# A change to a kernel

A Trainium2 kernel in raw Bass. Each change is traced through the code before it is run; then its result is given, and at the end why.

## The inputs

The reference program's inputs, by name, type and shape:

~~~text
x: float32 [256, 512]
src: int32 [4096]
dst: int32 [4096]
edge_weight: float32 [4096]
L0_gnn_weight: float32 [512, 512]
L0_gnn_bias: float32 [512]
L0_mix_Wq: float32 [512, 512]
L0_mix_bq: float32 [512]
L0_mix_Wk: float32 [512, 512]
L0_mix_bk: float32 [512]
L0_mix_Wv: float32 [512, 512]
L0_mix_bv: float32 [512]
L0_mix_Wp: float32 [512, 512]
L0_mix_bp: float32 [512]
L0_ffn_r_w1: float32 [512, 128]
L0_ffn_r_b1: float32 [128]
L0_ffn_r_w2: float32 [128, 3]
L0_ffn_r_b2: float32 [3]
L0_ffn_wq0: float32 [512, 512]
L0_ffn_wk0: float32 [512, 512]
L0_ffn_wv0: float32 [512, 512]
L0_ffn_wo0: float32 [512, 512]
L0_ffn_wq1: float32 [512, 512]
L0_ffn_wk1: float32 [512, 256]
L0_ffn_wv1: float32 [512, 256]
L0_ffn_wo1: float32 [512, 512]
L0_ffn_wq2: float32 [512, 512]
L0_ffn_wk2: float32 [512, 64]
L0_ffn_wv2: float32 [512, 64]
L0_ffn_wo2: float32 [512, 512]
L1_gnn_Wm: float32 [512, 256]
L1_gnn_bm: float32 [256]
L1_gnn_W1: float32 [512, 128]
L1_gnn_b1: float32 [128]
L1_gnn_gamma: float32 [128]
L1_gnn_beta: float32 [128]
L1_gnn_W2: float32 [128, 512]
L1_gnn_b2: float32 [512]
L1_mix_Wq: float32 [512, 512]
L1_mix_Wk: float32 [512, 512]
L1_mix_Wv: float32 [512, 512]
L1_mix_Wo: float32 [512, 512]
L1_mix_omega_q: float32 [64, 64]
L1_mix_omega_k: float32 [64, 64]
L1_ffn_router_w1: float32 [128, 512]
L1_ffn_router_b1: float32 [128]
L1_ffn_router_w2: float32 [8, 128]
L1_ffn_router_b2: float32 [8]
L1_ffn_norm_s_w: float32 [512]
L1_ffn_norm_s_b: float32 [512]
L1_ffn_norm_t_w: float32 [512]
L1_ffn_norm_t_b: float32 [512]
L1_ffn_sp_in_w: float32 [4, 1536, 512]
L1_ffn_sp_in_b: float32 [4, 1536]
L1_ffn_sp_out_w: float32 [4, 512, 512]
L1_ffn_sp_out_b: float32 [4, 512]
L1_ffn_tq_w: float32 [4, 512, 512]
L1_ffn_tq_b: float32 [4, 512]
L1_ffn_tk_w: float32 [4, 512, 512]
L1_ffn_tk_b: float32 [4, 512]
L1_ffn_tv_w: float32 [4, 512, 512]
L1_ffn_tv_b: float32 [4, 512]
L1_ffn_tp_w: float32 [4, 512, 512]
L1_ffn_tp_b: float32 [4, 512]
L1_ffn_cross_in_w: float32 [1536, 512]
L1_ffn_cross_in_b: float32 [1536]
L1_ffn_cross_out_w: float32 [512, 512]
L1_ffn_cross_out_b: float32 [512]
L1_ffn_norm_mlp_w: float32 [512]
L1_ffn_norm_mlp_b: float32 [512]
L1_ffn_mlp_w1: float32 [2048, 512]
L1_ffn_mlp_b1: float32 [2048]
L1_ffn_mlp_w2: float32 [512, 2048]
L1_ffn_mlp_b2: float32 [512]
~~~

## The kernel

This version passes the check below. Parts that the changes do not touch are left out, as marked.

~~~python
from contextlib import ExitStack
import numpy as np
import concourse.bass as bass
from concourse import mybir
ALU = mybir.AluOpType
ACT = mybir.ActivationFunctionType
AX = mybir.AxisListType
F32 = mybir.dt.float32
BF16 = mybir.dt.bfloat16
I32 = mybir.dt.int32
F32R = mybir.dt.float32r
P = 128
N = 256
D = 512
H = 8
NT = N // P
DC = D // P
# ... lines 18 to 29 left out
SCALE = 0.125
# ... lines 31 to 58 left out
        if 0 <= i - 2 < H:
            out.append(f"{a}.t{i - 2}")
    return out
def both(*names):
    return [f"{n}.{t}" for n in names for t in range(2)]
JOBS = (both("xT0", "mix_v", "mix_k", "mix_q", "gnn") + ["mix.ks", "mix.kv", "mix.den"]
# ... lines 65 to 71 stand in the diff
        + attention_jobs("sp") + ["tm_k.1"] + both("tm_v", "sp.oT") + attention_jobs("tm")
        + both("cr_q", "tm.oT", "tm_o", "cr_k", "cr_v") + attention_jobs("cr")
        + both("cr.oT", "cr_o", "xT4") + [f"up.{j}" for j in range(FC // 2)] + both("down"))
# ... lines 75 to 80 stand in the diff
            "graph_out": "g.out.1", "sp_v": "sp_v.1", "tm_v": "tm_v.1", "cr_v": "cr_v.1", "cr_o": "cr_o.1",
            "down": "down.1"}
FIRST_CONSTS, IOTA_CONST, ALL_CONSTS = 3, 4, 16
LOW_ON_VECTOR = [4 * WEIGHTS.index(w) + c for w in ("mix_v", "mix_q", "ffn_q", "sp_q") for c in (1, 3)]
LOW_ON_POOL = [k for k in range(4 * len(WEIGHTS)) if k not in LOW_ON_VECTOR]
HIGH = both("xT0", "mix.oT", "xT1", "ffn.oT", "xT2", "g.msg", "per.oT", "sp.oT", "tm.oT", "cr.oT")
LN_IN0, LN_FFN, LN_IN1, LN_GRAPH, LN_X3, LN_Z, LN_MLP = range(7)
def build(nc, x, edges, gate, cols, rows, router_rows, routers, omegas, weights, ffn_w, sp_w, tm_w,
          sp_cols, tm_cols, sp_row, tm_row, out):
    with ExitStack() as ctx:
        def sb(name, shape, dt=F32):
            return ctx.enter_context(nc.sbuf_tensor(name, shape, dt))
        def sem(name):
            return ctx.enter_context(nc.semaphore(name))
# ... lines 95 to 99 left out
        XN = sb("XN", [P, NT, D])
        ZN = sb("ZN", [P, NT, D])
        XT = [sb(f"XT{i}", [P, DC, N], F32R) for i in range(2)]
        XT2 = [sb(f"XT2{i}", [P, DC, N], F32R) for i in range(2)]
        OT = [sb(f"OT{i}", [P, DC, N], F32R) for i in range(2)]
        zT = [sb(f"zT{i}", [P, N], F32R) for i in range(2)]
        Q = sb("Q", [P, DC, N])
        K = sb("K", [P, DC, N])
        V = sb("V", [P, NT, D])
        O = sb("O", [P, NT, D])
# ... lines 110 to 115 stand in the diff
        KV = sb("KV", [P, HP, P])
        KS = sb("KS", [P, HP, 2])
        att = sb("att", [P, NT, N])
        attT = sb("attT", [P, NT, N])
        ident = sb("ident", [P, P])
        ident16 = sb("ident16", [P, P], BF16)
# ... lines 122 to 127 left out
        scol = sb("scol", [P, 3 * DC])
# ... lines 129 to 174 left out
        msg = XT2
        SP, TM = XT, XT2
# ... lines 177 to 179 left out
        gf = [Q[:, 0:2, :], Q[:, 2:4, :], K[:, 0:2, :], K[:, 2:4, :]]
        banks = [ctx.enter_context(nc.psum_tensor(f"bank{i}", [P, 512], F32)) for i in range(8)]
        acc = banks[6:8]
        raw_loaded = [sem(f"raw_loaded{i}") for i in range(RAW)]
        high_done = sem("high_done")
        low_done = [sem("low_by_pool"), sem("low_by_vector")]
        high_taken = sem("high_taken")
# ... lines 187 to 192 stand in the diff
        acc_full, acc_read = sem("acc_full"), sem("acc_read")
        x_loaded = [sem(f"x_loaded{t}") for t in range(NT)]
        edges_loaded, params_loaded = sem("edges_loaded"), sem("params_loaded")
        scol_loaded, tcol_loaded = sem("scol_loaded"), sem("tcol_loaded")
        consts = sem("consts")
        gate_max, gate_all, gate_neg, gate_exp = sem("gate_max"), sem("gate_all"), sem("gate_neg"), sem("gate_exp")
        hots_src, hots_dst, hots_weighted = sem("hots_src"), sem("hots_dst"), sem("hots_weighted")
        hots_plain, hots_scaled = sem("hots_plain"), sem("hots_scaled")
        hots_used, counts_full, sums_full = sem("hots_used"), sem("counts_full"), sem("sums_full")
        dst_ready, sq_ready, row_sum, pool_read = sem("dst_ready"), sem("sq_ready"), sem("row_sum"), sem("pool_read")
        ln_var, ln_rstd, ln_out = sem("ln_var"), sem("ln_rstd"), sem("ln_out")
        biases_added = sem("biases_added")
        deg_ready, dinv_ready = sem("deg_ready"), sem("dinv_ready")
        adj_ready, att_ready = sem("adj_ready"), sem("att_ready")
        phi_in, phi_exp, phi_ready = sem("phi_in"), sem("phi_exp"), sem("phi_ready")
        score_max = sem("score_max")
        logit_max, logit_exp, route_ready = sem("logit_max"), sem("logit_exp"), sem("route_ready")
        out_ready, out_stored = sem("out_ready"), sem("out_stored")
        dve_step = sem("dve_step")
        def bank(job):
            return banks[TURN[job][1]]
        def filled(eng, job):
            eng.wait_ge(full[TURN[job][1]], TURN[job][0] + 1)
        def stored(eng, job):
            eng.wait_ge(read[TURN[job][1]], TURN[job][0] + 1)
        def full_of(job):
            return full[TURN[job][1]]
        def read_of(job):
            return read[TURN[job][1]]
        def quarter(w, c):
            return 4 * WEIGHTS.index(w) + c
        def low_ready(eng, k):
            if k in LOW_ON_VECTOR:
                eng.wait_ge(low_done[1], LOW_ON_VECTOR.index(k) + 1)
            else:
                eng.wait_ge(low_done[0], LOW_ON_POOL.index(k) + 1)
# ... lines 229 to 231 left out
        def high_out(eng, job):
            eng.wait_ge(high_taken, HIGH.index(job) + 1)
# ... lines 234 to 244 left out
        def column(name, i=0):
            return col[:, COLS[name][0] + i:COLS[name][0] + i + 1]
        def token(t):
            return slice(t * P, (t + 1) * P)
        block = ctx.enter_context(nc.Block())
        @block.sync
        def _(sp):
            sp.dma_start(edge_i[:, :, :], edges).then_inc(edges_loaded, 16)
            sp.dma_start(ew[:, 0, :], gate).then_inc(edges_loaded, 16)
            for t in range(NT):
                sp.dma_start(X[:, t, :], x[t * P:(t + 1) * P, :]).then_inc(x_loaded[t], 16)
            index = {}
            def load_row(name):
# ... lines 258 to 267 left out
                sp.dma_start(row(name), src.partition_broadcast(P)).then_inc(row_loaded[i % ROWS], 16)
            def load_weight(w):
                family, part = (w.split("_") + [""])[:2]
                for c in range(DC):
                    k = quarter(w, c)
                    if k >= RAW:
                        sp.wait_ge(high_done, k - RAW + 1)
# ... lines 275 to 281 left out
                    sp.dma_start(wraw[:, k % RAW, :], src).then_inc(raw_loaded[k % RAW], 16)
            for w in WEIGHTS:
                if w == "ffn_q":
                    sp.wait_ge(route_ready, 1)
                    index["ffn"] = nc.sync.value_load(ridx[0:1, 0:1], min_val=0, max_val=K0 - 1)
                if w == "sp_q":
                    sp.wait_ge(route_ready, 2)
# ... lines 289 to 299 left out
                if w == "mix_v":
                    sp.dma_start(col[:, :], cols).then_inc(params_loaded, 16)
                if w == "mix_p":
                    sp.dma_start(router_w[:, :, :], routers).then_inc(params_loaded, 16)
# ... lines 304 to 314 left out
        def _(pe):
            mm, transpose = nc.tensor.matmul, nc.tensor.transpose
            def take(job):
                turn, b = TURN[job]
                if turn:
                    pe.wait_ge(read[b], turn)
                return banks[b]
            def three(out, lhs, rhs, first, last):
                mm(out, lhs[0], rhs[0], start=first, stop=False)
                mm(out, lhs[0], rhs[1], start=False, stop=False)
                return mm(out, lhs[1], rhs[0], start=False, stop=last)
# ... lines 326 to 350 left out
            def turn_tile(prefix, src, n, t):
                pe.wait_ge(ln_out, 2 * n + t + 1)
                ps = take(f"{prefix}.{t}")
                for c in range(DC):
                    last = transpose(ps[:, token(c)], src[:, t, token(c)], ident[:, :])
                last.then_inc(full_of(f"{prefix}.{t}"), 1)
            def to_features(prefix, src, n):
                for t in range(NT):
                    turn_tile(prefix, src, n, t)
            def per_token(w, src, t, turned=None):
                if turned:
                    high_out(pe, f"{turned}.{t}")
                ps = take(f"{w}.{t}")
                with_high(ps, w, src, t)
                if turned:
                    stored(pe, f"{turned}.{t}")
                with_low(ps, w, src, t)
# ... lines 368 to 404 left out
            def per_feature(w, src, j, job=None):
                ps = take(job or f"{w}.{j % 2}")
                features_with_high(ps, w, src, j, range(DC), True)
                features_with_low(ps, w, src, j, range(DC)).then_inc(full_of(job or f"{w}.{j % 2}"), 1)
            def fresh_features(w, jobs, src, high, low):
                pss = [take(job) for job in jobs]
                for i in range(2):
                    high(i)
                    for j in range(2):
                        features_with_high(pss[j], w, src, j, (2 * i, 2 * i + 1), i == 0)
                for i in range(2):
                    low(i)
                    if i == 0:
                        for j in range(2):
                            features_with_low(pss[j], w, src, j, (0, 1))
                for j in range(2):
                    features_with_low(pss[j], w, src, j, (2, 3)).then_inc(full_of(jobs[j]), 1)
            def two_chunks(prefix, src, n):
                pss = [take(f"{prefix}.{j}") for j in range(2)]
                for t in range(NT):
                    pe.wait_ge(ln_out, 2 * n + t + 1)
                    for j in range(2):
                        for f in range(2):
                            at = f * N + t * P
                            last = transpose(pss[j][:, at:at + P], src[:, t, token(2 * j + f)], ident[:, :])
                        if t == NT - 1:
                            last.then_inc(full_of(f"{prefix}.{j}"), 1)
# ... lines 432 to 472 left out
            def linear_sums(name, kphi, v, first):
# ... lines 474 to 478 left out
                last.then_inc(full_of(f"{name}.ks"), 1)
# ... lines 480 to 484 left out
                last.then_inc(full_of(f"{name}.kv"), 1)
            def linear_products(name, qphi, first):
# ... lines 487 to 489 left out
                for t in range(NT):
                    for p in range(HP):
                        at = t * H + 2 * p
                        last = mm(ps[:, at:at + 2], qphi[:, p, token(t)], KS[:, p, :], start=True, stop=True)
                last.then_inc(full_of(f"{name}.den"), 1)
                stored(pe, f"{name}.kv")
                for t in range(NT):
# ... lines 497 to 499 left out
                    last.then_inc(full_of(f"{name}.num.{t}"), 1)
            def heads_to_features(name):
                for t in range(NT):
                    if name in ATTENTIONS:
                        pe.wait_ge(acc_read, 1 + 2 * ATTENTIONS.index(name) + t + 1)
                    else:
                        stored(pe, f"{name}.num.{t}")
                    ps = take(f"{name}.oT.{t}")
                    for c in range(DC):
                        last = transpose(ps[:, token(c)], O[:, t, token(c)], ident[:, :])
                    last.then_inc(full_of(f"{name}.oT.{t}"), 1)
            def router_hidden(n):
# ... lines 512 to 516 left out
                last.then_inc(full_of(f"r{n}.hid"), 1)
            def router_logits(n):
                stored(pe, f"r{n}.hid")
                ps = take(f"r{n}.out")
                a, b = COLS[f"r{n}_w2"]
                mm(ps[0:1, 0:b - a], hid_c[:, :], col[:, a:b], start=True, stop=True)\
                    .then_inc(full_of(f"r{n}.out"), 1)
            def attention(name):
# ... lines 525 to 534 stand in the diff
                        last = mm(ps[:, t * N:t * N + keys], q[:, token(t)], k[:, 0:keys], start=True, stop=True)
                        if causal:
                            last = mm(ps[:, t * N + keys - P:t * N + keys], ident16[:, :], mask16[:, :], start=False,
                                      stop=True, skip_group_check=True)
                    last.then_inc(full_of(f"{name}.s{h}"), 1)
                def turn_probs(h):
# ... lines 541 to 544 left out
                    last.then_inc(full_of(f"{name}.t{h}"), 1)
# ... lines 546 to 603 left out
            def turn_table(job, table):
# ... lines 605 to 608 left out
                last.then_inc(full_of(job), 1)
            pe.wait_ge(acc_read, 1)
            turn_table("cntT", cnt)
            for t in range(NT):
# ... lines 613 to 619 left out
                last.then_inc(full_of(f"adj.{t}"), 1)
# ... lines 621 to 632 left out
            for j in range(2):
                per_feature("ffn_k", XT, j)
            pe.wait_ge(att_ready, 1)
            turn_table("attT", att)
            for t in range(NT):
                per_token("ffn_v", XT, t)
            attention("ffn")
# ... lines 640 to 660 stand in the diff
            stored(pe, "g.feat")
            stored(pe, "attT")
            for i, table in enumerate((attT, att)):
                ps = take(f"g.msg.{i}")
                for f in range(2):
                    for u in range(NT):
# ... lines 667 to 674 stand in the diff
            for t in range(NT):
                for c in range(DC):
                    last = three(ps[:, token(t)], of(msg, slice(None), c, token(t)), graph_w(DC * N + c * HID, HID),
                                 c == 0, c == DC - 1)
            last.then_inc(full_of("g.hid"), 1)
            for j in range(2):
# ... lines 681 to 685 left out
            last.then_inc(full_of("g.zT"), 1)
            for j in range(2):
                stored(pe, f"per_k.{j}")
            for job, lhs in (("kf", K), ("kn", ksq)):
                for t in range(NT):
# ... lines 691 to 694 left out
                    last.then_inc(full_of(f"per.{job}.{t}"), 1)
            pe.wait_ge(split_low, 1)
            for t in range(NT):
                ps = take(f"g.out.{t}")
                three(ps[:, :], of(zT, slice(None), token(t)), graph_w(DC * (N + HID), D), True, True)\
                    .then_inc(full_of(f"g.out.{t}"), 1)
            for j in range(2):
                stored(pe, f"per_q.{j}")
            for job, rhs in (("qf", Q), ("qn", qsq)):
                for j in range(2):
# ... lines 705 to 708 left out
                    last.then_inc(full_of(f"per.{job}.{j}"), 1)
# ... lines 710 to 720 left out
            pe.wait_ge(split_high, 2)
            for _ in both_halves("sp_q", XT):
                pe.wait_ge(split_low, 3)
            for j in range(2):
                per_feature("sp_k", XT, j)
            for t in range(NT):
                per_token("sp_v", XT, t)
            attention("sp")
            per_feature("tm_k", XT2, 1)
            for t in range(NT):
# ... lines 731 to 743 stand in the diff
                per_token("cr_v", TM, t)
            attention("cr")
            heads_to_features("cr")
            for t in range(NT):
                per_token("cr_o", OT, t, "cr.oT")
            two_chunks("xT4", ZN, LN_MLP)
            fresh_features("up_0", ["up.0", "up.1"], XT, lambda i: pe.wait_ge(split_high, 9 + i),
# ... lines 751 to 753 left out
            for t in range(NT):
# ... lines 755 to 762 left out
                last.then_inc(full_of(f"down.{t}"), 1)
        @block.vector
        def _(dve):
# ... lines 766 to 775 left out
            def ln_stats(n, t, src, width=D):
                link(v.bn_stats(bn[:, t, :], src[:, t, 0:width]))
                link(v.bn_aggr(mv[:, t, :], bn[:, t, :]))
                v.tensor_scalar(ve[:, t:t + 1], mv[:, t, 1:2], EPS, None, ALU.add).then_inc(ln_var, 1)
            def ln_apply(n, t, src, dst, width=D):
                dve.wait_ge(ln_rstd, 2 * n + t + 1)
                v.tensor_scalar(dst[:, t, 0:width], src[:, t, 0:width], mv[:, t, 0:1], rstd[:, t:t + 1],
                                ALU.subtract, ALU.mult).then_inc(ln_out, 1)
# ... lines 784 to 800 left out
            def weight_low(w):
                for c in range(DC):
                    k = quarter(w, c)
                    if k in LOW_ON_VECTOR:
                        dve.wait_ge(high_done, k + 1)
                        hi, lo = parts(k)
                        v.tensor_tensor(lo, wraw[:, k % RAW, :], hi.bitcast(F32), ALU.subtract).then_inc(low_done[1], 1)
            def turned_low(prefix, pair, t):
                job = f"{prefix}.{t}"
                high_out(dve, job)
                v.tensor_tensor(pair[1][:, :, token(t)], bank(job)[:, :].rearrange("p (c n) -> p c n", c=DC),
                                pair[0][:, :, token(t)].bitcast(F32), ALU.subtract).then_inc(read_of(job), 1)
            def chunks(ap, j):
                return ap[:, 2 * j:2 * j + 2, :]
            def by_chunk(job):
                return bank(job)[:, :].rearrange("p (c n) -> p c n", c=2)
            def add_row(job, dst, name):
                filled(dve, job)
                v.tensor_tensor(dst, bank(job)[:, :], row_there(name), ALU.add).then_inc(read_of(job), 1)
# ... lines 820 to 822 left out
            def elu_out(u, dst):
                dve.wait_ge(phi_exp, u + 1)
                v.scalar_tensor_tensor(dst, PR[:, u, :], 0.0, PT[:, u, :], ALU.max, ALU.add).then_inc(phi_ready, 1)
            def diagonals(name):
# ... lines 827 to 830 left out
                last.then_inc(read_of(f"{name}.ks"), 1)
# ... lines 832 to 835 left out
                last.then_inc(read_of(f"{name}.kv"), 1)
            def by_head(ap):
                return ap.rearrange("p (h d) -> p h d", h=H)
            def linear_out(name):
                filled(dve, f"{name}.den")
                v.reciprocal(den[:, :, :].rearrange("p t h -> p (t h)"), bank(f"{name}.den")[:, 0:NT * H])\
                    .then_inc(read_of(f"{name}.den"), 1)
                stored(dve, f"{name}.den")
                for t in range(NT):
                    job = f"{name}.num.{t}"
                    filled(dve, job)
                    v.tensor_tensor(by_head(O[:, t, :]), by_head(bank(job)[:, :]),
                                    den[:, t, :].unsqueeze(2).broadcast_to([P, H, 64]), ALU.mult)\
                        .then_inc(read_of(job), 1)
# ... lines 850 to 853 left out
            def pooled():
                v.tensor_tensor(pool_c[:, :], pool_t[:, 0, :], pool_t[:, 1, :], ALU.add).then_inc(pool_read, 1)
            def route(n, k, groups):
                w = k * groups
                a, b = (0, K0) if n == 0 else (K0, K0 + 2 * K1)
                lg, pr, hit, at = r[:, 0:w], r[:, 8:8 + w], r[:, 16:16 + w], r[:, 24:24 + groups]
                grouped = lambda ap: ap.rearrange("p (g k) -> p g k", g=groups)
                filled(dve, f"r{n}.out")
                v.tensor_tensor(lg, bank(f"r{n}.out")[0:1, 0:w], rrow[:, a:b], ALU.add).then_inc(read_of(f"r{n}.out"), 1)
# ... lines 863 to 875 left out
                v.tensor_scalar(ridx[:, 2 * n:2 * n + groups], at, 1.0, -1.0, ALU.max, ALU.add).then_inc(route_ready, 1)
            def spatial_low():
                for j in range(2):
                    job = f"sp_o.{j}"
                    dve.wait_ge(split_high, 5 + j)
                    for f in range(2):
                        c = 2 * j + f
                        last = v.scalar_tensor_tensor(SP[1][:, c, :], bank(job)[:, f * N:(f + 1) * N],
                                                      scol[:, 2 * DC + c:2 * DC + c + 1], SP[0][:, c, :].bitcast(F32),
                                                      ALU.add, ALU.subtract)
                    last.then_inc(read_of(job), 1)
            def attention(name):
                a, causal = ATTENTIONS.index(name), name == "tm"
                for i in range(H + 2):
# ... lines 890 to 899 left out
                    if i >= 2:
                        h, w = i - 2, 3 * P if causal else 4 * P
                        filled(dve, f"{name}.t{h}")
                        v.tensor_copy(PT[:, h % 4, 0:w], bank(f"{name}.t{h}")[:, 0:w]).then_inc(read_of(f"{name}.t{h}"), 1)
# ... lines 904 to 908 left out
                for t in range(NT):
                    v.tensor_tensor(by_head(O[:, t, :]), by_head(acc[t][:, :]),
                                    rprob[:, t, :].unsqueeze(2).broadcast_to([P, H, 64]), ALU.mult).then_inc(acc_read, 1)
            def add_to_x(job):
                t = int(job[-1])
                filled(dve, job)
                v.tensor_tensor(X[:, t, :], bank(job)[:, :], X[:, t, :], ALU.add).then_inc(read_of(job), 1)
                stored(dve, job)
            def scaled_query(job, j, bias):
                filled(dve, job)
                for f in range(2):
# ... lines 920 to 925 stand in the diff
                    c = 2 * j + f
                    last = v.tensor_scalar(dst[:, c, :], bank(job)[:, f * N:(f + 1) * N], column(w, c), column(b, c),
                                           ALU.mult, ALU.add)
                return last
            def low_of(pair, whole, j, high):
                dve.wait_ge(split_high, high)
# ... lines 932 to 935 left out
            v.tensor_scalar(edge_f[:, 2, :], edge_i[:, 1, :], -1.0, None, ALU.mult).then_inc(dst_ready, 1)
# ... lines 937 to 941 left out
            v.tensor_scalar(gmax[:, 2:3], gmax[:, 1:2], 0.0, -1.0, ALU.max, ALU.mult).then_inc(gate_neg, 1)
# ... lines 943 to 958 left out
            for t in range(NT):
                job = f"mix_k.{t}"
                filled(dve, job)
                v.tensor_tensor(PR[:, t, :], bank(job)[:, :], row_there("mix_k"), ALU.add).then_inc(read_of(job), 1)
# ... lines 963 to 966 left out
            for j in range(2):
# ... lines 968 to 972 left out
                last.then_inc(read_of(job), 1)
# ... lines 974 to 994 left out
            last.then_inc(read_of("cntT"), 1)
# ... lines 996 to 999 left out
            v.tensor_reduce(deg[:, :], adj[:, :, :], AX.X, ALU.add).then_inc(deg_ready, 1)
# ... lines 1001 to 1004 left out
            def add_adj(t):
                job = f"adj.{t}"
                filled(dve, job)
                v.scalar_tensor_tensor(X[:, t, :], bank(job)[:, :], dinv[:, t:t + 1], X[:, t, :], ALU.mult, ALU.add)\
                    .then_inc(read_of(job), 1)
# ... lines 1010 to 1027 left out
            weight_low("ffn_q")
            dve.wait_ge(row_sum, 1)
            v.tensor_scalar(valid[:, :], rowsum[:, :], 0.0, None, ALU.is_gt)
            link(v.tensor_scalar(rsum[:, :], rowsum[:, :], 1e-6, None, ALU.add))
            link(v.reciprocal(rsum[:, :], rsum[:, :]))
            for t in range(NT):
# ... lines 1034 to 1042 stand in the diff
            for t in range(NT):
                turned_low("ffn.oT", OT, t)
# ... lines 1045 to 1054 stand in the diff
                            brow[:, 0:N].unsqueeze(1).broadcast_to([P, NT, N]), ALU.add).then_inc(read_of("g.feat"), 1)
            for i in range(2):
                job = f"g.msg.{i}"
                high_out(dve, job)
                v.tensor_tensor(chunks(msg[1], i), by_chunk(job), chunks(msg[0], i).bitcast(F32), ALU.subtract)\
                    .then_inc(read_of(job), 1)
            filled(dve, "per_v.1")
            v.tensor_copy(V[:, 1, :], bank("per_v.1")[:, :]).then_inc(read_of("per_v.1"), 1)
            filled(dve, "g.hid")
            v.tensor_tensor(hgr, bank("g.hid")[:, 0:N].rearrange("p (t n) -> p t n", t=NT),
                            brow[:, N:N + HID].unsqueeze(1).broadcast_to([P, NT, HID]), ALU.add)\
                .then_inc(read_of("g.hid"), 1)
# ... lines 1067 to 1072 left out
            v.tensor_scalar(zTf, bank("g.zT")[:, 0:N], column("gamma"), column("beta"), ALU.mult, ALU.add)\
                .then_inc(read_of("g.zT"), 1)
# ... lines 1075 to 1078 left out
            def exp_in(u, f_job, n_job):
                filled(dve, f_job)
                v.tensor_scalar(PR[:, u, :], bank(f_job)[:, :], 50.0, None, ALU.min).then_inc(read_of(f_job), 1)
                filled(dve, n_job)
                v.tensor_scalar(PT[:, u, :], bank(n_job)[:, :], 1e-16, -0.5, ALU.max, ALU.mult)\
                    .then_inc(read_of(n_job), 1)
            def exp_out(u, dst):
                dve.wait_ge(phi_exp, 4 + u + 1)
                v.scalar_tensor_tensor(dst, PT[:, u, :], 1e-8, PR[:, u, :], ALU.max, ALU.mult).then_inc(phi_ready, 1)
# ... lines 1088 to 1102 left out
            linear_out("per")
            for t in range(NT):
                last = v.tensor_tensor(X[:, t, :], X[:, t, :], graph_out[:, t, :], ALU.add)
            link(last)
            for t in range(NT):
                turned_low("per.oT", OT, t)
# ... lines 1109 to 1115 stand in the diff
                pool_tile(job).then_inc(read_of(job), 1)
                stored(dve, job)
            pooled()
            for t in range(NT):
                ln_stats(LN_Z, t, XN)
            ln_apply(LN_Z, 0, XN, ZN)
            route(1, K1, 2)
            scale_shift("xT3.1", xsf, 1, "ns_w", "ns_b").then_inc(full_form, 1)
            dve.wait_ge(split_high, 1)
            scale_shift("xT3.0", xsf, 0, "ns_w", "ns_b").then_inc(full_form, 1)
            dve.wait_ge(full_form, 2)
            for j in range(2):
                low_of(XT, chunks(xsf, j), j, 1 + j).then_inc(split_low, 1)
            weight_low("sp_q")
            for j in range(2):
                low_of(XT2, chunks(xtf, j), j, 3 + j).then_inc(split_low, 1)
# ... lines 1132 to 1137 stand in the diff
            dve.wait_ge(tcol_loaded, 16)
            for j in range(2):
                scaled_query(f"tm_q.{j}", j, lambda c: tcol[:, c:c + 1])
            for t in range(NT):
                add_row(f"tm_v.{t}", V[:, t, :], "tm_v")
            for t in range(NT):
# ... lines 1144 to 1149 left out
            for j in range(2):
                job = f"tm_o.{j}"
                filled(dve, job)
                for f in range(2):
                    c = 2 * j + f
                    last = v.scalar_tensor_tensor(tmf[:, c, :], bank(job)[:, f * N:(f + 1) * N],
                                                  tcol[:, 2 * DC + c:2 * DC + c + 1], xtf[:, c, :], ALU.add, ALU.add)
                last.then_inc(read_of(job), 1)
# ... lines 1158 to 1163 stand in the diff
            for t in range(NT):
                turned_low("cr.oT", OT, t)
            for t in range(NT):
                last = v.tensor_tensor(XN[:, t, :], XN[:, t, :], row_there("cr_o"), ALU.add)
            link(last)
            for t in range(NT):
                job = f"cr_o.{t}"
                filled(dve, job)
# ... lines 1172 to 1178 stand in the diff
            scale_shift("xT4.0", xsf, 0, "nm_w", "nm_b").then_inc(full_form, 1)
            dve.wait_ge(full_form, 4)
            for j in range(2):
                low_of(XT, chunks(xsf, j), j, 9 + j).then_inc(read_of(f"xT4.{j}"), 1)
            for other in (XN[:, :, :], row_there("down").unsqueeze(1).broadcast_to([P, NT, D])):
                link(v.tensor_tensor(X[:, :, :], X[:, :, :], other, ALU.add))
# ... lines 1185 to 1189 left out
            for t in range(NT):
                job = f"down.{t}"
                filled(dve, job)
                v.tensor_tensor(ZN[:, t, :], bank(job)[:, :], X[:, t, :], ALU.add).then_inc(out_ready, 1)
        @block.scalar
        def _(act):
            s = nc.scalar
            def round_quarter(k):
# ... lines 1198 to 1201 left out
                s.copy(parts(k)[0], wraw[:, k % RAW, :]).then_inc(high_done, 1)
            def weight_high(w):
                for c in range(DC):
                    round_quarter(quarter(w, c))
            def target_hots(g):
# ... lines 1207 to 1214 left out
                s.activation(hots(g)[0][:, :, 1, :], sq16[:, g % 2, :, :], ACT.Relu, bias=1.0, scale=-1.0).then_inc(hots_dst, 1)
            def scaled_hots(g):
                act.wait_ge(hots_plain, g - PLAIN + 1)
                h, hlo = hots(g)
                for c in range(EG):
                    for i, o in enumerate((h[:, c, 2, :], h[:, c, 3, :], hlo[:, c, :])):
# ... lines 1221 to 1228 stand in the diff
                        act.wait_ge(pool_read, t + 1)
                    s.copy(pair[0][:, :, token(t)], bank(job)[:, :].rearrange("p (c n) -> p c n", c=DC))\
                        .then_inc(high_taken, 1)
            def elu_exp(u):
                act.wait_ge(phi_in, u + 1)
# ... lines 1234 to 1238 left out
            def attention(name, *meanwhile):
                a, causal = ATTENTIONS.index(name), name == "tm"
                quarters = [quarter(w, c) for w in meanwhile for c in range(DC)]
                for h in range(H):
# ... lines 1243 to 1249 left out
                    last.then_inc(read_of(f"{name}.s{h}"), 1)
                    for k in quarters[2 * h - 2:2 * h] if h else []:
                        round_quarter(k)
            def shifted(job, dst, bias, j, scale=1.0):
                for f in range(2):
                    c = 2 * j + f
                    last = s.activation(dst[:, c, :], bank(job)[:, f * N:(f + 1) * N], ACT.Identity, bias=bias(c),
                                        scale=scale if isinstance(scale, float) else scale(c))
                return last
            def scaled(job, dst, j, square=None):
                filled(act, job)
                flat = lambda ap: ap[:, 2 * j:2 * j + 2, :].rearrange("p c n -> p (c n)")
                last = s.activation(flat(dst), bank(job)[:, :], ACT.Copy, scale=SCALE)
# ... lines 1263 to 1268 stand in the diff
            for c in range(2):
                round_quarter(quarter("mix_v", c))
            act.wait_ge(gate_neg, 1)
            s.activation(ew[:, 1, :], ew[:, 0, :], ACT.Exp, bias=gmax[:, 2:3]).then_inc(gate_exp, 1)
            round_quarter(quarter("mix_v", 2))
            turned_high("xT0", XT)
# ... lines 1275 to 1297 left out
            s.activation(hid_c[:, :], bank("r0.hid")[:, 0:1], ACT.Relu, bias=column("r0_b1"), scale=1.0 / N)\
                .then_inc(read_of("r0.hid"), 1)
            act.wait_ge(logit_max, 1)
            s.activation(r[:, 8:8 + K0], r[:, 0:K0], ACT.Exp, bias=r[:, 32:33], accum_out=r[:, 34:35]).then_inc(logit_exp, 1)
            weight_high("ffn_q")
            weight_high("ffn_k")
            act.wait_ge(sums_full, 1)
            for t in range(NT):
# ... lines 1306 to 1312 stand in the diff
            take_whole("ffn_v.0", V[:, 0, :])
# ... lines 1314 to 1327 stand in the diff
                performer_exp(u, job)
            weight_high("per_o")
            for u, job in enumerate(both("per.qn")):
                performer_exp(2 + u, job)
            turned_high("per.oT", OT)
            filled(act, "r1.hid")
            s.activation(hid_c[:, :], bank("r1.hid")[:, 0:1], ACT.Gelu, bias=column("r1_b1"),
                         scale=1.0 / N).then_inc(read_of("r1.hid"), 1)
# ... lines 1336 to 1338 left out
            for j in range(2):
# ... lines 1340 to 1342 left out
                shifted(f"xT3.{j}", XT[0], lambda c: column("ns_b", c), j, lambda c: column("ns_w", c))\
                    .then_inc(split_high, 1)
            for w in ("sp_q", "sp_k"):
                weight_high(w)
            act.wait_ge(full_form, 2)
            for j in range(2):
                shifted(f"xT3.{j}", xtf, lambda c: column("nt_b", c), j, lambda c: column("nt_w", c))\
# ... lines 1350 to 1361 stand in the diff
                filled(act, f"tm_k.{j}")
                shifted(f"tm_k.{j}", K, lambda c: tcol[:, DC + c:DC + c + 1], j).then_inc(read_of(f"tm_k.{j}"), 1)
            turned_high("sp.oT", OT)
            attention("tm", "cr_q", "tm_o", "cr_k")
            for j in range(2):
                filled(act, f"sp_o.{j}")
# ... lines 1368 to 1380 stand in the diff
            for j in range(2):
                filled(act, f"xT4.{j}")
                if j == 1:
                    act.wait_ge(full_form, 3)
                shifted(f"xT4.{j}", XT[0], lambda c: column("nm_b", c), j, lambda c: column("nm_w", c))\
                    .then_inc(split_high, 1)
            for j in range(FC // 2):
# ... lines 1388 to 1391 left out
                for f in range(2):
                    last = s.activation(gf[j % 4][:, f, :], bank(job)[:, f * N:(f + 1) * N], ACT.Gelu,
                                        bias=column("up_b", 2 * j + f))
                last.then_inc(read_of(job), 1)
# ... lines 1396 to 1398 left out
        def _(pool):
# ... lines 1400 to 1414 left out
            def weight_low(w):
                for c in range(DC):
                    k = quarter(w, c)
                    if k in LOW_ON_POOL:
                        pool.wait_ge(high_done, k + 1)
                        hi, lo = parts(k)
                        g.tensor_tensor(lo, wraw[:, k % RAW, :], hi.bitcast(F32), ALU.subtract).then_inc(low_done[0], 1)
# ... lines 1422 to 1463 left out
            for i, name in enumerate(("gnn", "mix_p")):
                slot = BIAS_ROWS.index(name)
                pool.wait_ge(row_loaded[slot % ROWS], 16 * (slot // ROWS + 1))
                for t in range(NT):
                    g.tensor_tensor(X[:, t, :], X[:, t, :], row(name), ALU.add).then_inc(biases_added, 1)
# ... lines 1469 to 1503 left out
    for j, part in enumerate("qkv"):
# ... lines 1505 to 1553 left out
~~~

## The check

Each version is built for the chip and then run in the instruction-level simulator with its race detector on. The run must end, and the outputs must be finite and agree with the reference within bounds. A version can fail by a data race, a semaphore race, a deadlock, NaN or inf, wrong values, a read of memory that it has not written, or a refusal by the build. The simulator fills memory that was never written with NaN and refuses most reads of bytes that still belong to an earlier tile.

## Change 1, to the kernel above

~~~diff
--- before.py
+++ after.py
@@ -65,7 +65,7 @@
         + both("mix.num", "mix.oT") + ["cntT", "mix_p.0", "adj.0", "mix_p.1", "adj.1"]
         + both("xT1") + ["r0.hid", "r0.out"] + both("ffn_q", "ffn_k") + ["attT"] + both("ffn_v")
         + attention_jobs("ffn") + both("ffn.oT", "ffn_o")
-        + both("xT2") + ["g.feat"] + both("per_k", "g.msg", "per_v") + ["g.hid"] + both("per_q")
+        + ["xT2.0", "g.feat", "per_v.0", "xT2.1"] + both("per_k", "g.msg") + ["per_v.1", "g.hid"] + both("per_q")
         + ["g.zT"] + both("per.kf", "per.kn", "g.out", "per.qf", "per.qn")
         + ["per.ks", "per.kv", "per.den"] + both("per.num", "per.oT", "per_o")
         + both("r1.xT") + ["r1.hid", "r1.out"] + both("xT3", "sp_q", "sp_k", "sp_v")
@@ -75,6 +75,7 @@
 ROTATING = 6
 TURN = {name: divmod(i, ROTATING) for i, name in enumerate(JOBS)}
 ATTENTIONS = ["ffn", "sp", "tm", "cr"]
+SPLIT_SCORES = ["ffn", "sp", "cr"]
 LAST_JOB = {w: f"{w}.1" for w in WEIGHTS} | {"graph": "g.out.1"}
 LAST_JOB |= {f"up_{i}": f"up.{2 * i + 1}" for i in range(4)} | {f"down_{i}": "down.1" for i in range(4)}
 ROW_DONE = {"mix_k": "mix_k.1", "mix_v": "mix_v.1", "gnn": "mix_p.1", "mix_p": "mix_p.1", "graph_in": "g.hid",
@@ -110,6 +111,9 @@
         with ExitStack() as early:
             PR = early.enter_context(nc.sbuf_tensor("PR", [P, 4, NT * N], F32))
             PT = early.enter_context(nc.sbuf_tensor("PT", [P, 4, NT * N], F32))
+            with ExitStack() as attending:
+                QR, KR = [[attending.enter_context(nc.sbuf_tensor(f"{name}{i}", [P, DC, N], F32R)) for i in range(2)]
+                          for name in ("QR", "KR")]
             big = early.enter_context(nc.sbuf_tensor("big", [P, FC * N], F32))
         G = [sb(f"G{i}", [P, FC, N], F32R) for i in range(2)]
         big2 = sb("big2", [P, 1024])
@@ -187,6 +191,7 @@
         full_form = sem("full_form")
         split_high = sem("split_high")
         split_low = sem("split_low")
+        q_high, q_low, k_high = sem("q_high"), sem("q_low"), sem("k_high")
         row_loaded = [sem(f"row_loaded{i}") for i in range(ROWS)]
         full = [sem(f"bank_full{i}") for i in range(ROTATING)]
         read = [sem(f"bank_read{i}") for i in range(ROTATING)]
@@ -525,10 +530,20 @@
                 a, causal = ATTENTIONS.index(name), name == "tm"
                 def scores(h):
                     if h % 4 == 0:
-                        stored(pe, f"{name}_q.{h // 4}")
                         stored(pe, f"{name}_k.{h // 4}")
+                        if causal:
+                            stored(pe, f"{name}_q.{h // 4}")
+                        else:
+                            pe.wait_ge(q_low, 2 * SPLIT_SCORES.index(name) + h // 4 + 1)
                     ps = take(f"{name}.s{h}")
                     lo = 64 * (h % 2)
+                    if not causal:
+                        for t in range(NT):
+                            q, k = [[part[lo:lo + 64, h // 2, at] for part in pair]
+                                    for pair, at in ((QR, token(t)), (KR, slice(None)))]
+                            last = three(ps[:, t * N:(t + 1) * N], q, k, True, True)
+                        last.then_inc(full_of(f"{name}.s{h}"), 1)
+                        return
                     q, k = Q[lo:lo + 64, h // 2, :], K[lo:lo + 64, h // 2, :]
                     for t in range(NT):
                         keys = (t + 1) * P if causal else N
@@ -640,21 +655,23 @@
             heads_to_features("ffn")
             for t in range(NT):
                 per_token("ffn_o", OT, t, "ffn.oT")
-            to_features("xT2", XN, LN_IN1)
             for c in range(DC):
                 low_ready(pe, quarter("graph", c))
-            ps = take("g.feat")
-            for t in range(NT):
+            for t in range(NT):
+                turn_tile("xT2", XN, LN_IN1, t)
+                if t == 0:
+                    ps = take("g.feat")
                 high_out(pe, f"xT2.{t}")
                 for c in range(DC):
                     for i, part in enumerate(graph_w(c * N, N)):
                         mm(ps[:, t * N:(t + 1) * N], XT[0][:, c, token(t)], part, start=t == c == i == 0, stop=False,
                            skip_group_check=True)
-            for t in range(NT):
                 stored(pe, f"xT2.{t}")
                 for c in range(DC):
                     last = mm(ps[:, t * N:(t + 1) * N], XT[1][:, c, token(t)], graph_w(c * N, N)[0], start=False,
                               stop=c == DC - 1, skip_group_check=True)
+                if t == 0:
+                    per_token("per_v", XT, 0)
             last.then_inc(full_of("g.feat"), 1)
             for j in range(2):
                 per_feature("per_k", XT, j)
@@ -667,8 +684,7 @@
                         last = mm(ps[:, f * N:(f + 1) * N], mfeat[:, u, token(f)], table[:, u, :], start=u == 0,
                                   stop=u == NT - 1)
                 last.then_inc(full_of(f"g.msg.{i}"), 1)
-            for t in range(NT):
-                per_token("per_v", XT, t)
+            per_token("per_v", XT, 1)
             for i in range(2):
                 stored(pe, f"g.msg.{i}")
             ps = take("g.hid")
@@ -731,13 +747,13 @@
                 per_token("tm_v", XT2, t)
             heads_to_features("sp")
             attention("tm")
-            fresh_features("cr_q", ["cr_q.0", "cr_q.1"], SP, lambda i: pe.wait_ge(split_high, 5 + i),
-                           lambda i: stored(pe, f"sp_o.{i}"))
-            heads_to_features("tm")
-            for t in range(NT):
-                stored(pe, f"tm.oT.{t}")
-            for j in range(2):
-                per_feature("tm_o", OT, j)
+            def spatial_low(i):
+                if i == 0:
+                    heads_to_features("tm")
+                stored(pe, f"sp_o.{i}")
+            fresh_features("cr_q", ["cr_q.0", "cr_q.1"], SP, lambda i: pe.wait_ge(split_high, 5 + i), spatial_low)
+            fresh_features("tm_o", ["tm_o.0", "tm_o.1"], OT, lambda i: high_out(pe, "tm.oT.1"),
+                           lambda i: [stored(pe, f"tm.oT.{t}") for t in range(NT)])
             fresh_features("cr_k", ["cr_k.0", "cr_k.1"], TM, lambda i: pe.wait_ge(split_high, 7 + i),
                            lambda i: pe.wait_ge(split_low, 6 + i))
             for t in range(NT):
@@ -920,6 +936,18 @@
                     last = v.tensor_scalar(Q[:, 2 * j + f, :], bank(job)[:, f * N:(f + 1) * N], bias(2 * j + f), SCALE,
                                            ALU.add, ALU.mult)
                 last.then_inc(read_of(job), 1)
+            def query_low(name, j):
+                dve.wait_ge(q_high, 2 * SPLIT_SCORES.index(name) + j + 1)
+                v.tensor_tensor(chunks(QR[1], j), chunks(Q, j), chunks(QR[0], j).bitcast(F32), ALU.subtract)\
+                    .then_inc(q_low, 1)
+            def key_low(name, j, bias):
+                job = f"{name}_k.{j}"
+                dve.wait_ge(k_high, 2 * SPLIT_SCORES.index(name) + j + 1)
+                for f in range(2):
+                    c = 2 * j + f
+                    last = v.scalar_tensor_tensor(KR[1][:, c, :], bank(job)[:, f * N:(f + 1) * N], bias(c),
+                                                  KR[0][:, c, :].bitcast(F32), ALU.add, ALU.subtract)
+                last.then_inc(read_of(job), 1)
             def scale_shift(job, dst, j, w, b):
                 filled(dve, job)
                 for f in range(2):
@@ -1034,9 +1062,15 @@
                 last = v.tensor_scalar(att[:, t, :], att[:, t, :], rsum[:, t:t + 1], None, ALU.mult)
             last.then_inc(att_ready, 1)
             for j in range(2):
+                job = f"ffn_q.{j}"
+                dve.wait_ge(q_high, j + 1)
+                v.scalar_tensor_tensor(chunks(QR[1], j), by_chunk(job), SCALE, chunks(QR[0], j).bitcast(F32), ALU.mult,
+                                       ALU.subtract).then_inc(q_low, 1)
+            for j in range(2):
                 job = f"ffn_k.{j}"
-                filled(dve, job)
-                v.tensor_copy(chunks(K, j), by_chunk(job)).then_inc(read_of(job), 1)
+                dve.wait_ge(k_high, j + 1)
+                v.tensor_tensor(chunks(KR[1], j), by_chunk(job), chunks(KR[0], j).bitcast(F32), ALU.subtract)\
+                    .then_inc(read_of(job), 1)
             filled(dve, "ffn_v.1")
             v.tensor_copy(V[:, 1, :], bank("ffn_v.1")[:, :]).then_inc(read_of("ffn_v.1"), 1)
             attention("ffn")
@@ -1045,10 +1079,10 @@
             for t in range(NT):
                 add_to_x(f"ffn_o.{t}")
                 ln_stats(LN_IN1, t, X)
-            for t in range(NT):
+                if t:
+                    turned_low("xT2", XT, 0)
                 ln_apply(LN_IN1, t, X, XN)
-            for t in range(NT):
-                turned_low("xT2", XT, t)
+            turned_low("xT2", XT, 1)
             filled(dve, "g.feat")
             brow = row_there("graph_in")
             v.tensor_tensor(mfeat, bank("g.feat")[:, :].rearrange("p (t n) -> p t n", t=NT),
@@ -1109,7 +1143,6 @@
             for t in range(NT):
                 add_to_x(f"per_o.{t}")
                 ln_stats(LN_X3, t, X)
-            for t in range(NT):
                 ln_apply(LN_X3, t, X, XN)
             for t in range(NT):
                 job = f"r1.xT.{t}"
@@ -1132,6 +1165,10 @@
             dve.wait_ge(scol_loaded, 16)
             for j in range(2):
                 scaled_query(f"sp_q.{j}", j, lambda c: scol[:, c:c + 1])
+            for j in range(2):
+                query_low("sp", j)
+            for j in range(2):
+                key_low("sp", j, lambda c: scol[:, DC + c:DC + c + 1])
             for t in range(NT):
                 add_row(f"sp_v.{t}", V[:, t, :], "sp_v")
             attention("sp")
@@ -1158,6 +1195,10 @@
             for j in range(2):
                 stored(dve, f"tm_o.{j}")
                 low_of(TM, chunks(tmf, j), j, 7 + j).then_inc(split_low, 1)
+            for j in range(2):
+                query_low("cr", j)
+            for j in range(2):
+                key_low("cr", j, lambda c: column("cr_bk", c))
             for t in range(NT):
                 add_row(f"cr_v.{t}", V[:, t, :], "cr_v")
             attention("cr")
@@ -1172,7 +1213,6 @@
                 v.tensor_tensor(XN[:, t, :], bank(job)[:, :], XN[:, t, :], ALU.add).then_inc(read_of(job), 1)
                 stored(dve, job)
                 ln_stats(LN_MLP, t, XN)
-            for t in range(NT):
                 ln_apply(LN_MLP, t, XN, ZN)
             scale_shift("xT4.1", xsf, 1, "nm_w", "nm_b").then_inc(full_form, 1)
             dve.wait_ge(split_high, 9)
@@ -1221,8 +1261,8 @@
                         e = g * EG + c
                         last = s.activation(o, h[:, c, 1, :], ACT.Copy, scale=ew[:, 1 + i, e:e + 1])
                 last.then_inc(hots_scaled, 1)
-            def turned_high(prefix, pair):
-                for t in range(NT):
+            def turned_high(prefix, pair, tiles=range(NT)):
+                for t in tiles:
                     job = f"{prefix}.{t}"
                     filled(act, job)
                     if prefix == "xT1":
@@ -1263,6 +1303,14 @@
                 if square is not None:
                     last = s.activation(flat(square), bank(job)[:, :], ACT.Square, scale=SCALE)
                 last.then_inc(read_of(job), 1)
+            def query_high(name):
+                for j in range(2):
+                    stored(act, f"{name}_q.{j}")
+                    s.copy(QR[0][:, 2 * j:2 * j + 2, :], Q[:, 2 * j:2 * j + 2, :]).then_inc(q_high, 1)
+            def key_high(name, bias):
+                for j in range(2):
+                    filled(act, f"{name}_k.{j}")
+                    shifted(f"{name}_k.{j}", KR[0], bias, j).then_inc(k_high, 1)
             def take_whole(job, dst):
                 filled(act, job)
                 s.copy(dst, bank(job)[:, :]).then_inc(read_of(job), 1)
@@ -1306,7 +1354,13 @@
                 last = s.activation(att[:, t, :], acc[t][:, N:], ACT.Copy, accum_out=rowsum[:, t:t + 1])
             last.then_inc(row_sum, 1)
             for j in range(2):
-                scaled(f"ffn_q.{j}", Q, j)
+                filled(act, f"ffn_q.{j}")
+                s.activation(QR[0][:, 2 * j:2 * j + 2, :].rearrange("p c n -> p (c n)"), bank(f"ffn_q.{j}")[:, :], ACT.Copy,
+                             scale=SCALE).then_inc(q_high, 1)
+            for j in range(2):
+                filled(act, f"ffn_k.{j}")
+                s.copy(KR[0][:, 2 * j:2 * j + 2, :].rearrange("p c n -> p (c n)"), bank(f"ffn_k.{j}")[:, :])\
+                    .then_inc(k_high, 1)
             weight_high("ffn_v")
             take_whole("attT", attT[:, :, :].rearrange("p t n -> p (t n)"))
             weight_high("ffn_o")
@@ -1314,14 +1368,15 @@
             attention("ffn", "graph", "per_k", "per_v")
             turned_high("ffn.oT", OT)
             weight_high("per_q")
-            turned_high("xT2", XT)
+            turned_high("xT2", XT, [0])
+            take_whole("per_v.0", V[:, 0, :])
+            turned_high("xT2", XT, [1])
             for j in range(2):
                 scaled(f"per_k.{j}", K, j, ksq)
             for i in range(2):
                 job = f"g.msg.{i}"
                 filled(act, job)
                 s.copy(msg[0][:, 2 * i:2 * i + 2, :].rearrange("p c n -> p (c n)"), bank(job)[:, :]).then_inc(high_taken, 1)
-            take_whole("per_v.0", V[:, 0, :])
             for j in range(2):
                 scaled(f"per_q.{j}", Q, j, qsq)
             for u, job in enumerate(both("per.kn")):
@@ -1350,12 +1405,11 @@
                     .then_inc(read_of(f"xT3.{j}"), 1)
                 stored(act, f"xT3.{j}")
                 s.copy(XT2[0][:, 2 * j:2 * j + 2, :], xtf[:, 2 * j:2 * j + 2, :]).then_inc(split_high, 1)
-            for w in ("sp_v", "tm_q"):
-                weight_high(w)
+            weight_high("sp_v")
+            query_high("sp")
+            weight_high("tm_q")
             act.wait_ge(scol_loaded, 16)
-            for j in range(2):
-                filled(act, f"sp_k.{j}")
-                shifted(f"sp_k.{j}", K, lambda c: scol[:, DC + c:DC + c + 1], j).then_inc(read_of(f"sp_k.{j}"), 1)
+            key_high("sp", lambda c: scol[:, DC + c:DC + c + 1])
             attention("sp", "tm_k", "tm_v", "sp_o")
             act.wait_ge(tcol_loaded, 16)
             for j in range(2):
@@ -1368,13 +1422,12 @@
                 shifted(f"sp_o.{j}", SP[0], lambda c: scol[:, 2 * DC + c:2 * DC + c + 1], j).then_inc(split_high, 1)
             turned_high("tm.oT", OT)
             weight_high("cr_v")
+            query_high("cr")
             for j in range(2):
                 stored(act, f"tm_o.{j}")
                 s.copy(TM[0][:, 2 * j:2 * j + 2, :], tmf[:, 2 * j:2 * j + 2, :]).then_inc(split_high, 1)
             weight_high("cr_o")
-            for j in range(2):
-                filled(act, f"cr_k.{j}")
-                shifted(f"cr_k.{j}", K, lambda c: column("cr_bk", c), j).then_inc(read_of(f"cr_k.{j}"), 1)
+            key_high("cr", lambda c: column("cr_bk", c))
             attention("cr", "up_0", "up_1", "up_2")
             turned_high("cr.oT", OT)
             weight_high("up_3")
~~~

### Trace

**Step 1. Diff walk, in order.**
- JOBS: `xT2.0, g.feat, per_v.0, xT2.1`, then per_k, g.msg, `per_v.1`, `g.hid`. Bank turns move.
- `SPLIT_SCORES` indexes q_high, q_low and k_high.
- QR and KR: 4 F32R tensors of [P, 4, 256], 4 KiB each, released before `big`.
- Semaphores q_high, q_low, k_high.
- PE `scores`: the non-causal form waits k stored and q_low, then three F32R products per t.
- PE xT2, g.feat and per_v interleaved; per_v.1 after g.msg.
- PE cr_q, tm.oT and tm_o reordered; tm_o by `fresh_features`.
- DVE `query_low`, `key_low`.
- DVE ffn_q and ffn_k low parts into QR[1], KR[1].
- DVE xT2 low and layer norm interleaved; LN_X3 and LN_MLP loops merged.
- DVE sp and cr lows added.
- ACT `turned_high` takes tiles; `query_high`, `key_high`; ffn_q and ffn_k highs; per_v.0 moved between the xT2 tiles; sp and cr highs.

**Step 2. Numbering the jobs up to ffn.** The JOBS head gives 10 jobs (0 to 9), then mix.ks, mix.kv, mix.den (10 to 12), mix.num and mix.oT (13 to 16), cntT to adj.1 (17 to 21), xT1 (22, 23), r0.hid and r0.out (24, 25). So ffn_q.0 is 26, ffn_q.1 27, ffn_k 28 and 29, attT 30, ffn_v.0 31, ffn_v.1 32. With `divmod(i, 6)`, ffn_q.0 is turn 4 in bank 2, ffn_q.1 turn 4 in bank 3, ffn_v.0 turn 5 in bank 1, ffn_v.1 turn 5 in bank 2.

**Step 3. Space for QR and KR.** PR and PT take 8 KiB each. QR and KR take 16 KiB above them. The eight up jobs give FC = 16, so `big` is 16 KiB and starts where QR starts; the two G tensors together are 32 KiB over the same area. The high-water mark does not grow. Which views live in `big` stands in left-out lines 129 to 174, so overlap with xtf or hots cannot be decided here.

**Step 4. Are the new score operands legal?** `three(ps[:, t * N:(t + 1) * N], q, k, True, True)` has 64 contraction rows, 128 output partitions and 256 columns, in one 2 KiB bank. The start for t = 1 clears the bank's written bits, but t = 0's sum is already finished and its data stays, as the Trainium skill's PSUM page says. Within each t the second and third products follow the start with no other start between. The DVE ops have one PSUM input each. This closes.

**Step 5. Who releases the banks of ffn_q?** The old `scaled(f"ffn_q.{j}", Q, j)` ended in `last.then_inc(read_of(job), 1)`. That call is removed. The new ACT instruction is `s.activation(QR[0]..., bank(f"ffn_q.{j}")...).then_inc(q_high, 1)`. The new DVE instruction reads the same bank by `by_chunk(job)` and ends in `ALU.subtract).then_inc(q_low, 1)`. Neither raises `read_of("ffn_q.j")`. Could another line do it? The left-out lines are unchanged and stood beside the old increment. Every turn counts one increment per job, so a second one there would already have broken the count. By contrast ffn_k ends in `.then_inc(read_of(job), 1)`, and sp_q gets its increment in `scaled_query`.

**Step 6. Running the bank counts.** Bank 2 holds jobs 2, 8, 14, 20, 26. Jobs 2, 8, 14 and 20 bring read[2] to 4. ffn_q.0 is taken with `wait_ge(read[2], 4)`, which passes. It is read but adds nothing, so read[2] stays 4. PE continues: ffn_k.0 and ffn_k.1 use banks 4 and 5, attT uses bank 0 with turn 5, and ffn_v.0 uses bank 1 with turn 5; their previous holders are jobs 22, 23, 24 and 25, none of them ffn_q. Then `per_token("ffn_v", XT, 1)` calls `take("ffn_v.1")`, which is `pe.wait_ge(read[2], 5)`. The only increment that could make 5 before it is ffn_q.0's, which does not exist. Later holders of bank 2 increment only after PE fills them, which lies behind this wait.

**Step 7. Does anything else free PE?** DVE goes on to `filled(dve, "ffn_v.1")`, which needs PE's fill. ACT takes ffn_v.0 and then reaches attention, waiting on ffn scores that PE has not issued. All three stand still. Bank 3 would stop the next job the same way: ffn.s0 is job 33 in bank 3 by the printed list if attention_jobs starts with it, and it needs read[3] at 5.

**Step 8. Is something met earlier?** q_high and k_high for ffn wait on 1 and 2, raised in order by ACT alone. DVE waits q_high j + 1 before reading the bank, so ACT and DVE do not meet in it. PE's q_low for ffn is raised by DVE alone to 1 and 2. No printed fault comes ahead of ffn_v.1.

**Step 9. xT2 reorder.** PE takes xT2.0, g.feat, per_v.0, xT2.1 as JOBS lists them. ACT takes xT2.0, per_v.0, xT2.1, so `HIGH` order is kept. DVE does apply(0), add_to_x(1), stats(1), turned_low(0), apply(1), turned_low(1). PE needs low 0 before per_v.0 and xT2.1, and DVE gives it without needing xT2.1. No cycle appears.

**Step 10. tm tail.** `spatial_low(0)` takes tm.oT after cr_q.0 and cr_q.1, matching JOBS. tm_o's high part waits `high_out(pe, "tm.oT.1")`, which covers both tiles of OT[0] because ACT raises high_taken in order; its low part waits both stored. ACT's `query_high("cr")` needs cr_q read by DVE; that scaling is in left-out lines 1144 to 1149. PE's path to filling cr_q needs only sp_o, acc_read and weights, so the printed part holds.

**Step 11. sp and cr splits.** Indices 3, 4 and 5, 6 for q_high, k_high and q_low match the raise order ffn, sp, cr. Before ACT rewrites QR[0] for cr, it has waited for the sp score banks, whose matmuls came after q_low. These close.

**Step 12. Weighing.** The missing release of ffn_q's banks is certain on every schedule and stops PE at `take("ffn_v.1")` with read[2] at 4 against 5. A possible overlap of QR and KR with live views of `big` is unseen; an overlap with xtf would matter only after this point. The forecast is a hang, found by the simulator.

Verdict before the run: it deadlocks (chance of passing: 4 in 100).

### Result

The version deadlocked.

~~~text
DeadlockException: Deadlock detected!
simulate(): machine quiescent with 26 timeline(s) still parked — deadlock:
  core 0 I-1404: parked on SemWait { wait: SyncWait { sync_type: semaphore, id: 134, ant_name: Some("bank_read2"), wait_mode: sem_ge_imm, wait_value: Some(5), wait_reg: None }, receive_overhead_ns: 12 }
  core 0 I-267: parked on SemWait { wait: SyncWait { sync_type: semaphore, id: 112, ant_name: Some("high_done"), wait_mode: sem_ge_imm, wait_value: Some(37), wait_reg: None }, receive_overhead_ns: 0 }
  core 0 I-3773: parked on SemWait { wait: SyncWait { sync_type: semaphore, id: 128, ant_name: Some("bank_full2"), wait_mode: sem_ge_imm, wait_value: Some(6), wait_reg: None }, receive_overhead_ns: 7 }
[cut]
~~~

## Trying a fix

Steps 5 to 7 found it: `bank_read2` parked at 5 is `take("ffn_v.1")`, and `bank_full2` at 6 fits DVE's `filled` for that job. The message is cut; the owner of `high_done` 37 is unseen. DVE's last bank read must release each ffn_q bank; `ffn` scores can wait on that.

~~~diff
--- before.py
+++ after.py
@@ -532,8 +532,8 @@
                     if h % 4 == 0:
                         stored(pe, f"{name}_k.{h // 4}")
-                        if causal:
+                        if causal or name == "ffn":
                             stored(pe, f"{name}_q.{h // 4}")
                         else:
-                            pe.wait_ge(q_low, 2 * SPLIT_SCORES.index(name) + h // 4 + 1)
+                            pe.wait_ge(q_low, 2 * SPLIT_SCORES.index(name) + h // 4 - 1)
                     ps = take(f"{name}.s{h}")
                     lo = 64 * (h % 2)
@@ -1066,5 +1066,5 @@
                 dve.wait_ge(q_high, j + 1)
                 v.scalar_tensor_tensor(chunks(QR[1], j), by_chunk(job), SCALE, chunks(QR[0], j).bitcast(F32), ALU.mult,
-                                       ALU.subtract).then_inc(q_low, 1)
+                                       ALU.subtract).then_inc(read_of(job), 1)
             for j in range(2):
                 job = f"ffn_k.{j}"
~~~

Both ffn_q banks get their fifth release after the ACT and DVE reads, so `take("ffn_v.1")` passes. That same release follows both QR halves, so it also guards the scores. `q_low` now counts only sp and cr: waits 1, 2 and 3, 4 match `query_low`. No space changes. Later risks remain: views sharing bytes with QR and KR, and the unseen DVE order around tm and cr. Chance of passing: 72 in 100.

The patched version passed the check.

The run confirms that the build and simulator accept the release and the renumbered `q_low` waits; it was not run on a chip. The patch cures the fault, and for the `ffn` scores PE waits on the same DVE instruction as before, now through `read_of(job)`. Nothing of the change is given up, and no other printed place needs mending. The two hunks were tested only together. That `filled` owns the `bank_full2` wait remains a likely reading.

## Why change 1 failed

The rule comes from the code: `take` needs one `read` increment per earlier job of the bank. Before the change, `scaled(f"ffn_q.{j}", Q, j)` raised `read_of(job)` after its reads and so protected the turn. DVE may raise it now because it waits for `q_high` and so finishes after ACT's read. A chip would hang too; the Trainium skill's page on debugging hangs lists unsatisfiable semaphore waits as a cause.

The trace in hindsight. The forecast was right, and steps 5 and 6 decided it. Step 3 left open, because of left-out lines, whether QR and KR overlap live views of `big`; the patched version keeps that layout and passes, so no such overlap does harm in the simulator. Step 4 is too broad where it gives the DVE operations one PSUM input each: `query_low` has none, which keeps the limit all the same. Step 10 rested partly on unprinted lines, and its order passes too. The reorders of steps 9 and 10 stand unchanged in the patched version; of step 11 only the `q_low` indices were renumbered. Step 7's stop in bank 3 comes from the same missing increment and goes with the repair.

To carry over. When the instruction that reads a bank is replaced or split, check that the bank's release count is still raised once for the job, after all reads of the bank, and follow the next job that takes the same bank.
